# A change to a kernel

A Trainium2 kernel in raw Bass. Each change is traced through the code before it is run; then its result is given, and at the end why.

## The inputs

From the reference program:

~~~python
kernel_name = 'mk_xattn_ffn_d1_seqx_r8_4145a1'
~~~

The reference program's inputs, by name, type and shape:

~~~text
x: float32 [4, 256, 256]
ctx_512: float32 [4, 256, 64]
L0_xattn_Wq: float32 [64, 64]
L0_xattn_Wk: float32 [64, 64]
L0_xattn_gamma_raw: float32 []
L0_ffn_router_w: float32 [32, 256]
L0_ffn_router_b: float32 [32]
L0_ffn_gate_w: float32 [32, 192, 256]
L0_ffn_up_w: float32 [32, 192, 256]
L0_ffn_down_w: float32 [32, 256, 192]
L0_ffn_shared_gate_w: float32 [192, 256]
L0_ffn_shared_up_w: float32 [192, 256]
L0_ffn_shared_down_w: float32 [256, 192]
~~~

## The kernel

This version passes the check below. Parts that the changes do not touch are left out, as marked.

~~~python
import concourse.bass as bass
from concourse import mybir
from contextlib import ExitStack
P = 128
NB, N, H, DC = 4, 256, 256, 64
TOK = NB * N
NJ = TOK // P
E, I, TOPK = 32, 192, 4
KTH = int(N * 0.3)
EPS = 1e-5
ROUTE_SCALE = 1.8
SIM_SCALE = 1.0 / 16.0
KH = H // P
IC = I // 2
GU = 2 * I
XW = H + E
MAX_TILES = E + (TOK * TOPK - E) // P
UNROLL = 4
LEAD = 3
GROUPS = -(-MAX_TILES // UNROLL)
EARLY = (NB - 1) * 2
NCOL = 72
assert NCOL >= GROUPS * UNROLL + 2 + LEAD and NCOL % 4 == 0
ROWS = TOK + P
NEG = -3.0e38
WGRP = 4
def build(nc, x, ctx_t, wqk, gamma, router_w, router_b, w_gu, w_down, ws_gu, ws_down, out):
    f32, f16 = mybir.dt.float32, mybir.dt.float16
    i32, u32 = mybir.dt.int32, mybir.dt.uint32
    ALU = mybir.AluOpType
    ACT = mybir.ActivationFunctionType
    AX = mybir.AxisListType.X
    rows_dram = nc.dram_tensor("token_rows", (ROWS, XW), f32, kind="Internal").ap()
    acc_dram = [nc.dram_tensor(f"acc{a}", (ROWS, H), f32, kind="Internal").ap() for a in range(2)]
    ctx = ExitStack()
    with ctx:
        def sb(name, shape, dt=f32):
            return ctx.enter_context(nc.sbuf_tensor(name, shape, dt))
        def sem(name):
            return ctx.enter_context(nc.semaphore(name))
# ... lines 41 to 46 left out
        x_sb = sb("x_sb", [P, NJ, H])
        xg_sb = x_sb[:, 0:5, :].rearrange("p j h -> p (j h)")[:, 0:4 * XW].rearrange("p (u w) -> p u w", u=4)
        arena = sb("arena", [P, 3584 + 16 * NCOL])
        ctx_sb = arena[0:DC, 0:1024]
        qt_sb = arena[0:DC, 1024:2048]
        kt_sb = arena[0:DC, 2048:3072]
        s_sb = [wgu_sb[:, E - 1, 0:2 * N].rearrange("p (i n) -> p i n", i=2), arena[:, 3072:3584].rearrange("p (i n) -> p i n", i=2)]
        sig_sb = arena[:, 3584:4096].rearrange("p (i n) -> p i n", i=2)
        a_sb = arena[:, 4096:4608].rearrange("p (i n) -> p i n", i=2)
        onehot = arena[:, 0:512].bitcast(f16).rearrange("p (c e) -> p c e", e=E)
        prod = arena[:, 512:1536].rearrange("p (c e) -> p c e", e=E)
        slot_oh = arena[:, 1536:3584].bitcast(f16).rearrange("p (c s) -> p c s", s=P)
        tile_oh = arena[:, 3584:3584 + 16 * NCOL].bitcast(f16).rearrange("p (c t) -> p c t", t=NCOL)
        work_sb = sb("work_sb", [P, 2, N])
        wqk_sb = sb("wqk_sb", [DC, 2 * DC])
        xn_sb = sb("xn_sb", [P, 2, H])
        xt_sb = sb("xt_sb", [P, 2, KH * P])
        sg_sb = sb("sg_sb", [P, 2, I])
# ... lines 65 to 76 left out
        iota_h = sb("iota_h", [P, P], f16)
        pidx_i = sb("pidx_i", [P, NJ], i32)
        tok1 = sb("tok1", [P, NJ])
# ... lines 80 to 83 left out
        mv1 = sb("mv1", [P, NJ, 2])
        r1 = sb("r1", [P, 6, NJ])
        half = sb("half", [P, 1])
        st2 = sb("st2", [P, 2, 6])
        mv2 = sb("mv2", [P, 2, 2])
        r2 = sb("r2", [P, 5, 2])
# ... lines 90 to 94 left out
        ex = sb("ex", [P, NJ, TOPK])
        sm = sb("sm", [P, 3, NJ])
        rw = sb("rw", [P, NJ, TOPK])
        comb = sb("comb", [P, NJ, E])
        cnt_i = sb("cnt_i", [P, 2, E], i32)
        ntl = work_sb[:, 0, 0:4 * E].rearrange("p (n e) -> p n e", e=E)
        srank = work_sb[:, 1, :].rearrange("p (j e) -> p j e", e=E)
        sl_f = sb("sl_f", [P, NJ * TOPK])
        sl_i = work_sb[:, 0, 4 * E:4 * E + 3 * NJ * TOPK].bitcast(i32).rearrange("p (n c) -> p n c", n=3)
        sl_p = sb("sl_p", [P, 2, NJ * TOPK])
        ecol = sb("ecol", [P, 1])
        ediag = sb("ediag", [P, NCOL], f16)
        etile = sb("etile", [P, NCOL])
# ... lines 108 to 110 left out
        ring_row = sb("ring_row", [P, 2, 7], i32)
        groups_i = sb("groups_i", [P, 2], i32)
        zero_i = sb("zero_i", [P, 1], i32)
        wslot = sb("wslot", [P, UNROLL])
        pk = [ctx.enter_context(nc.psum_tensor(f"pk{n}", [P, 512], f32)) for n in range(8)]
        xnt_ps = [pk[4], pk[0]]
        l_ctx, l_x, l_gam, l_rt, l_ws = sem("l_ctx"), sem("l_x"), sem("l_gam"), sem("l_rt"), sem("l_ws")
        l_w = [sem(f"l_w{n}") for n in range(2 * E // WGRP)]
        c_pool, c_dve, c_ready = sem("c_pool"), sem("c_dve"), sem("c_ready")
        qk_mm, qk_ev = sem("qk_mm"), sem("qk_ev")
        sim_mm, sim_ev, sig_ev, masked = sem("sim_mm"), sem("sim_ev"), sem("sig_ev"), sem("masked")
        gam_rdy, st1_rdy, pre_rdy, pool_ch = sem("gam_rdy"), sem("st1_rdy"), sem("pre_rdy"), sem("pool_ch")
        chain_k = [sem(f"chain_k{i}") for i in range(2)]
# ... lines 124 to 127 left out
        sy_mm, sy_ev = sem("sy_mm"), sem("sy_ev")
        d_rows = [[sem(f"d_rows{b}{i}") for i in range(2)] for b in range(2)]
        d_acc = [sem(f"d_acc{i}") for i in range(2)]
        d_zero, d_comb = sem("d_zero"), sem("d_comb")
        v_rdy, ex_rdy, comb_rdy, oh_rdy, rank_mm = sem("v_rdy"), sem("ex_rdy"), sem("comb_rdy"), sem("oh_rdy"), sem("rank_mm")
        ed_rdy, et_mm, slots_rdy, rw_rdy, toh_rdy, tab_mm = (sem(n) for n in ("ed_rdy", "et_mm", "slots_rdy", "rw_rdy", "toh_rdy", "tab_mm"))
        tab_rdy = sem("tab_rdy")
        g_done = [sem(f"g_done{u}") for u in range(UNROLL)]
        row_cp = sem("row_cp")
        t_mm, t_ev, g_mm, g_silu, h_rdy = sem("t_mm"), sem("t_ev"), sem("g_mm"), sem("g_silu"), sem("h_rdy")
        ht_mm, ht_ev, y_mm, y_ev, w_rdy = sem("ht_mm"), sem("ht_ev"), sem("y_mm"), sem("y_ev"), sem("w_rdy")
        sc_done = [sem(f"sc_done{a}") for a in range(2)]
        issued = sem("issued")
        scattered, experts_end = sem("scattered"), sem("experts_end")
        f_ld = [sem(f"f_ld{c}") for c in range(NB)]
        f_add, f_st = sem("f_add"), sem("f_st")
        fin = wgu_sb[:, 0:6, :].rearrange("p e w -> p (e w)")[:, 0:2 * NJ * H].rearrange("p (a j h) -> p a j h", a=2, j=NJ)
        block = ctx.enter_context(nc.Block())
        @block.sync
        def _(sp):
            sp.dma_start(ctx_sb, ctx_t).then_inc(l_ctx, 16)
            sp.dma_start(wqk_sb[:, :], wqk).then_inc(l_ctx, 16)
            sp.dma_start(x_sb[:, :, :], x.rearrange("(j p) h -> p j h", p=P)).then_inc(l_x, 16)
            sp.dma_start(wsgu_sb[:, :], ws_gu).then_inc(l_ws, 16)
            sp.dma_start(wsd_sb[:, :], ws_down).then_inc(l_ws, 16)
            sp.wait_ge(c_ready, 1)
            sp.dma_start(rows_dram[TOK:ROWS, :], zero_sb).then_inc(d_zero, 16)
            for j in range(NJ):
                sp.dma_start(acc_dram[1][j * P:(j + 1) * P, :], gu_cp[:, 1, 0:H]).then_inc(d_zero, 16)
            for b in range(NB):
                for n in (2 * b, 2 * b + 1):
                    e0 = n * WGRP
                    if n == E // WGRP - 1:
                        sp.wait_ge(masked, 2 * NB - 2)
                    sp.dma_start(wgu_sb[:, e0:e0 + WGRP, :], w_gu[:, e0:e0 + WGRP, :]).then_inc(l_w[2 * n], 16)
                    sp.dma_start(wd_sb[:, e0:e0 + WGRP, :], w_down[:, e0:e0 + WGRP, :]).then_inc(l_w[2 * n + 1], 16)
                for i in range(2):
                    n = 2 * b + i
                    sp.wait_ge(xn_rdy, n + 1)
                    sp.dma_start(rows_dram[n * P:(n + 1) * P, 0:H], xn_of[b % 2][:, i, :]).then_inc(d_rows[b % 2][i], 16)
                for i in range(2):
                    n = 2 * b + i
                    sp.wait_ge(sy_ev, n + 1)
                    sp.dma_start(acc_dram[0][n * P:(n + 1) * P, :], x_sb[:, n, :]).then_inc(d_acc[i], 16)
            sp.wait_ge(scattered, 1)
            sp.wait_ge(experts_end, 1)
            for b in range(NB):
                for a in range(2):
                    sp.dma_start(fin[:, a, 2 * b:2 * b + 2, :],
                                 acc_dram[a][b * N:(b + 1) * N, :].rearrange("(j p) h -> p j h", p=P)).then_inc(f_ld[b], 16)
            for b in range(NB):
                sp.wait_ge(f_add, b + 1)
                sp.dma_start(out[b * N:(b + 1) * N, :].rearrange("(j p) h -> p j h", p=P),
                             fin[:, 0, 2 * b:2 * b + 2, :]).then_inc(f_st, 16)
            sp.wait_ge(f_st, 16 * NB)
        @block.gpsimd
        def _(pool):
            pool.memset(zero_sb, 0.0).then_inc(c_ready, 1)
            pool.memset(half[:, :], -0.5).then_inc(c_pool, 1)
            pool.memset(ident[:, :], 0.0).then_inc(c_pool, 1)
            pool.memset(ones_h[:, :], 1.0).then_inc(c_pool, 1)
            pool.memset(ones_f[:, :], 1.0).then_inc(c_pool, 1)
            pool.memset(zero_i[:, :], 0).then_inc(c_pool, 1)
            pool.iota(iota_i, [[1, P]], base=0, channel_multiplier=0).then_inc(c_pool, 1)
            pool.iota(pidx_i[:, :], [[P, NJ]], base=0, channel_multiplier=1).then_inc(c_pool, 1)
            pool.wait_ge(c_ready, 1)
            for a in range(2):
                pool.dma_start(acc_dram[a][TOK:ROWS, :], gu_cp[:, 1, 0:H]).then_inc(sc_done[a], 16)
            pool.wait_ge(c_pool, 7)
            pool.affine_select(out=ident[:, :], in_=ident[:, :], compare_op=ALU.not_equal, fill=1.0, base=0,
                               pattern=[[-1, P]], channel_multiplier=1).then_inc(c_pool, 1)
            pool.affine_select(out=before_h[:, :], in_=ones_h[:, :], compare_op=ALU.is_gt, fill=0.0, base=0,
                               pattern=[[1, P]], channel_multiplier=-1).then_inc(c_pool, 1)
            pool.tensor_copy(iota_f[:, :], iota_i).then_inc(c_pool, 1)
            pool.tensor_copy(iota_h[:, :], iota_i).then_inc(c_pool, 1)
            pool.tensor_copy(pidx[:, :], pidx_i[:, 0:1]).then_inc(c_pool, 1)
            pool.tensor_scalar(tok1[:, :], pidx_i[:, :], 1.0, None, ALU.add).then_inc(c_pool, 1)
            pool.tensor_scalar(pad_row[:, :], pidx_i[:, 0:1], float(TOK + 1), None, ALU.add).then_inc(c_pool, 1)
            pool.wait_ge(gam_rdy, 1)
            pool.tensor_scalar(gam[:, 2:3], gam[:, 1:2], -1.0, 1.0, ALU.mult, ALU.add).then_inc(c_pool, 1)
            pool.tensor_scalar(gam[:, 3:4], gam[:, 1:2], 0.5, None, ALU.mult).then_inc(c_pool, 1)
            pool.wait_ge(c_pool, 16)
            chain = [0]
            def link(ins):
                chain[0] += 1
                ins.then_inc(pool_ch, 1)
                pool.wait_ge(pool_ch, chain[0])
            def rstd(t, var, n):
                link(pool.tensor_scalar(t[:, 0, :], var, EPS, None, ALU.add))
                link(pool.tensor_tensor(out=t[:, 1, :], in0=t[:, 0, :], in1=half[:, 0:1].to_broadcast([P, n]), op=ALU.pow))
                link(pool.tensor_tensor(out=t[:, 2, :], in0=t[:, 1, :], in1=t[:, 1, :], op=ALU.mult))
                link(pool.tensor_tensor(out=t[:, 3, :], in0=t[:, 2, :], in1=t[:, 0, :], op=ALU.mult))
                link(pool.tensor_scalar(t[:, 2, :], t[:, 3, :], -0.5, 1.5, ALU.mult, ALU.add))
                link(pool.tensor_tensor(out=t[:, 1, :], in0=t[:, 1, :], in1=t[:, 2, :], op=ALU.mult))
            pool.wait_ge(st1_rdy, 1)
            rstd(r1, mv1[:, :, 1], NJ)
            link(pool.tensor_scalar(r1[:, 4, :], mv1[:, :, 0], -1.0, None, ALU.mult))
            link(pool.tensor_scalar(r1[:, 5, :], r1[:, 1, :], gam[:, 2:3], None, ALU.mult))
            link(pool.tensor_tensor(out=r1[:, 3, :], in0=r1[:, 5, :], in1=r1[:, 4, :], op=ALU.mult))
            link(pool.tensor_scalar(r1[:, 2, :], r1[:, 5, :], 1.0, None, ALU.add))
            for j in range(NJ):
                pool.tensor_scalar(x_sb[:, j, :], x_sb[:, j, :], r1[:, 2, j:j + 1], r1[:, 3, j:j + 1],
                                   ALU.mult, ALU.add).then_inc(pre_rdy, 1)
            for b in range(NB):
                pool.wait_ge(st2_rdy, b + 1)
                rstd(r2, mv2[:, :, 1], 2)
                link(pool.tensor_scalar(r2[:, 4, :], mv2[:, :, 0], -1.0, None, ALU.mult))
                for i in range(2):
                    if b > 1:
                        pool.wait_ge(xnt_mm, 2 * b - 3 + i)
                        pool.wait_ge(d_rows[b % 2][i], 16 * (b // 2))
                    pool.tensor_scalar(xn_of[b % 2][:, i, :], x_sb[:, 2 * b + i, :], r2[:, 4, i:i + 1], r2[:, 1, i:i + 1],
                                       ALU.add, ALU.mult).then_inc(xn_rdy, 1)
                for i in range(2):
                    n = 2 * b + i
# ... lines 243 to 245 left out
                    link(pool.tensor_tensor(out=h_sb[:, i, :], in0=gu_cp[:, i, 0:I], in1=sg_sb[:, i, :], op=ALU.mult))
                    pool.tensor_tensor(out=h_sb[:, i, :], in0=h_sb[:, i, :], in1=gu_cp[:, i, I:GU], op=ALU.mult).then_inc(sh_rdy, 1)
            oh = onehot.rearrange("p (j k) e -> p j k e", k=TOPK)
            part = xn_sb[:, :, :].rearrange("p i (j e) -> p i j e", e=E)
            def weighted(k, dst):
                return pool.tensor_tensor(out=dst, in0=oh[:, :, k, :], in1=rw[:, :, k:k + 1].to_broadcast([P, NJ, E]), op=ALU.mult)
            pool.wait_ge(rw_rdy, 1)
# ... lines 253 to 263 left out
            def gather(rows, u):
                pool.indirect_dma_start(xg_sb[:, u, :], None, rows_dram,
                                        bass.IndirectOffsetOnAxis(ap=rows.bitcast(u32), axis=0)).then_inc(g_done[u], 16)
            pool.wait_ge(d_zero, 16 * (NJ + 1))
            pool.wait_ge(d_comb, 16)
# ... lines 269 to 273 left out
            for t in range(LEAD + 2):
# ... lines 275 to 277 left out
                gather(slot_row[:, t:t + 1], t % UNROLL)
            pool.wait_ge(tab_rdy, 1)
            groups = pool.value_load(groups_i[0:1, 1:2], min_val=1, max_val=GROUPS)
            with pool.Fori(0, GROUPS) as g:
                with pool.If(g < groups):
                    for k in range(UNROLL):
                        h, v = k // 2, (k + 5) % UNROLL
                        if k % 2 == 0:
                            pool.wait_ge(t_mm, g * UNROLL + k + 3)
                            pool.tensor_tensor(out=ring_row[:, h, :], in0=slot_row[:, bass.ds(g * UNROLL + k, 7)],
                                               in1=zero_i[:, :].to_broadcast([P, 7]), op=ALU.add).then_inc(row_cp, 1)
                        pool.wait_ge(t_mm, g * UNROLL + k + 2)
                        pool.wait_ge(w_rdy, g * UNROLL + k + 2)
# ... lines 291 to 297 left out
                        pool.indirect_dma_start(acc_dram[k % 2],
                                                bass.IndirectOffsetOnAxis(ap=ring_row[:, h, k % 2:k % 2 + 1].bitcast(u32), axis=0),
                                                y_sb[:, k % 2, :], None, compute_op=ALU.add).then_inc(sc_done[k % 2], 16)
                        if k % 2:
                            pool.sem_clear(row_cp)
            for a in range(2):
                pool.wait_ge(sc_done[a], groups * (8 * UNROLL) + 16)
            pool.sem_inc(scattered, 1)
            for u in range(UNROLL):
                pool.wait_ge(g_done[u], groups * 16 + (32 if u == 0 else 16))
        @block.scalar
        def _(act):
            act.dma_start(gam[:, 0:1], gamma.to_broadcast([P, 1])).then_inc(l_gam, 16)
            act.dma_start(rw_sb[:, :], router_w).then_inc(l_rt, 16)
            act.dma_start(rb_sb[:, :], router_b.to_broadcast([P, E])).then_inc(l_rt, 16)
            act.wait_ge(l_gam, 16)
            act.activation(gam[:, 1:2], gam[:, 0:1], ACT.Sigmoid).then_inc(gam_rdy, 1)
            def qk_copy(hf):
                for m, dst in enumerate((qt_sb, kt_sb)):
                    act.wait_ge(qk_mm, 2 * hf + m + 1)
                    act.activation(dst[:, hf * 512:(hf + 1) * 512], pk[4 + 2 * hf + m][0:DC, :], ACT.Copy).then_inc(qk_ev, 1)
            def sim_copy(b):
                for i in range(2):
                    act.wait_ge(sim_mm, 2 * b + i + 1)
                    if b > 1:
                        act.wait_ge(masked, 2 * b - 3 + i)
                    act.activation(s_sb[b % 2][:, i, :], pk[1 + i][:, 0:N], ACT.Copy).then_inc(sim_ev, 1)
            def sim_sigmoid(b):
                for i in range(2):
                    if b:
                        act.wait_ge(masked, 2 * b - 1 + i)
                    act.activation(sig_sb[:, i, :], pk[1 + i][:, 0:N], ACT.Sigmoid, scale=SIM_SCALE).then_inc(sig_ev, 1)
            def shared_out(b):
                for i in range(2):
                    n = 2 * b + i
                    act.wait_ge(sht_mm, n + 1)
                    act.activation(ht_sb[:, i, :], pk[6 + i][0:IC, 0:2 * P], ACT.Copy).then_inc(sht_ev, 1)
                for i in range(2):
                    n = 2 * b + i
                    act.wait_ge(sy_mm, n + 1)
                    act.activation(x_sb[:, n, :], pk[6 + i][:, 2 * P:2 * P + H], ACT.Copy).then_inc(sy_ev, 1)
            qk_copy(0)
            sim_copy(0)
            sim_sigmoid(0)
            qk_copy(1)
            sim_copy(1)
            for b in range(NB):
                if b + 1 < NB:
                    sim_sigmoid(b + 1)
                if b + 2 < NB:
                    sim_copy(b + 2)
                if b:
                    shared_out(b - 1)
                for i in range(2):
                    n = 2 * b + i
                    act.wait_ge(xnt_mm, n + 1)
                    if n >= 2:
                        act.wait_ge(sgu_mm, n - 1)
                    act.activation(xt_sb[:, i, :], xnt_ps[i][:, 0:KH * P], ACT.Copy).then_inc(xnt_ev, 1)
                if b == 0:
                    act.wait_ge(d_zero, 16 * (NJ + 1))
                    for a in range(2):
                        act.wait_ge(sc_done[a], 16)
                for i in range(2):
                    n = 2 * b + i
                    act.wait_ge(sgu_mm, n + 1)
                    if n >= 2:
                        act.wait_ge(sh_rdy, n - 1)
                    act.activation(sg_sb[:, i, :], pk[6 + i][:, 0:I], ACT.Sigmoid)
                    act.activation(gu_cp[:, i, :], pk[6 + i][:, 0:GU], ACT.Copy).then_inc(sgu_ev, 1)
            act.wait_ge(v_rdy, 1)
            act.activation(ex[:, :, :], ex[:, :, :], ACT.Exp).then_inc(ex_rdy, 1)
            shared_out(NB - 1)
            act.wait_ge(comb_rdy, 1)
            act.dma_start(rows_dram[0:TOK, H:XW].rearrange("(j p) e -> p j e", p=P), comb[:, :, :]).then_inc(d_comb, 16)
            act.preload_act_table(ACT.Silu)
            for t in range(2):
                act.wait_ge(g_mm, t + 1)
                act.activation(sg_sb[:, t, :], pk[2 + t][:, 0:I], ACT.Silu).then_inc(g_silu, 1)
            act.wait_ge(ht_mm, 1)
            act.activation(ht_sb[:, 0, :], pk[4][0:IC, 0:2 * P], ACT.Copy).then_inc(ht_ev, 1)
            act.sem_inc(y_ev, 1)
            groups = act.value_load(groups_i[0:1, 1:2], min_val=1, max_val=GROUPS)
            with act.Fori(0, GROUPS) as g:
                with act.If(g < groups):
                    for k in range(UNROLL):
# ... lines 384 to 386 left out
                        act.wait_ge(ht_mm, g * UNROLL + k + 2)
                        act.activation(ht_sb[:, (k + 1) % 2, :], pk[4 + (k + 1) % 2][0:IC, 0:2 * P], ACT.Copy).then_inc(ht_ev, 1)
                        act.wait_ge(y_mm, g * UNROLL + k + 1)
                        act.wait_ge(w_rdy, g * UNROLL + k + 1)
                        if k < 2:
                            act.wait_ge(sc_done[k % 2], g * (8 * UNROLL) + 16)
                        else:
                            act.wait_ge(sc_done[k % 2], g * (8 * UNROLL) + 32)
                        act.activation(y_sb[:, k % 2, :], pk[6 + k % 2][:, 0:H], ACT.Copy, scale=wslot[:, k:k + 1]).then_inc(y_ev, 1)
        @block.vector
        def _(dve):
            dve.wait_ge(l_x, 16)
            for j in range(NJ):
                last = dve.bn_stats(st1[:, j, :], x_sb[:, j, :])
            last.then_inc(dve_ch, 1)
            dve.wait_ge(dve_ch, 1)
            for j in range(NJ):
                last = dve.bn_aggr(mv1[:, j, :], st1[:, j, :])
            last.then_inc(st1_rdy, 1)
            chain = [1]
            count = [0, 0]
            def link(ins):
                chain[0] += 1
                ins.then_inc(dve_ch, 1)
                dve.wait_ge(dve_ch, chain[0])
            def step(i, make):
                if count[i]:
                    dve.wait_ge(chain_k[i], count[i])
                count[i] += 1
                make().then_inc(chain_k[i], 1)
            def x1(b):
                dve.wait_ge(at_mm, b + 1)
                dve.wait_ge(pre_rdy, 2 * b + 2)
                dve.wait_ge(c_pool, 16)
                for i in range(2):
                    j = 2 * b + i
# ... lines 423 to 435 left out
            def router(b):
                dve.wait_ge(lg_mm, 2 * b + 2)
                dve.wait_ge(l_rt, 32)
                chain[0] += 1
                dve.tensor_tensor(out=lg_sb[:, :, :], in0=pk[5][:, 0:2 * E].rearrange("p (i e) -> p i e", i=2),
# ... lines 441 to 452 left out
            for b in range(NB):
# ... lines 454 to 473 left out
                for i in range(2):
# ... lines 475 to 478 left out
                    dve.scalar_tensor_tensor(out=a_sb[:, i, :], in0=s_sb[b % 2][:, i, :], scalar=m8[:, i, kth:kth + 1],
                                             in1=sig_sb[:, i, :], op0=ALU.is_ge, op1=ALU.mult).then_inc(masked, 1)
            def one_hots(j0, j1):
                n = j1 - j0
                link(dve.tensor_copy(idx_f[:, j0:j1, :], i8[:, j0:j1, 0:TOPK]))
                iota_b = iota_f[:, 0:E].rearrange("p (o e) -> p o e", o=1).to_broadcast([P, n * TOPK, E])
                idx_b = idx_f[:, j0:j1, :].rearrange("p j k -> p (j k)").rearrange("p (c o) -> p c o", o=1).to_broadcast([P, n * TOPK, E])
                dve.tensor_tensor(out=onehot[:, j0 * TOPK:j1 * TOPK, :], in0=iota_b, in1=idx_b, op=ALU.is_equal).then_inc(oh_rdy, 1)
            def ranks(j0, j1, rank_ps):
                n, c0, c1 = j1 - j0, j0 * TOPK, j1 * TOPK
                rank_b = rank_ps.rearrange("p (j o e) -> p j o e", o=1, e=E).to_broadcast([P, n, TOPK, E])
                link(dve.tensor_tensor(out=prod[:, c0:c1, :].rearrange("p (j k) e -> p j k e", k=TOPK),
                                       in0=onehot[:, c0:c1, :].rearrange("p (j k) e -> p j k e", k=TOPK), in1=rank_b, op=ALU.mult))
                link(dve.reduce_sum(sl_f[:, c0:c1], prod[:, c0:c1, :], axis=AX))
                link(dve.tensor_copy(sl_i[:, 0, c0:c1], sl_f[:, c0:c1]))
                dve.tensor_scalar(sl_i[:, 1, c0:c1], sl_i[:, 0, c0:c1], P - 1, None, ALU.bitwise_and)
                link(dve.tensor_scalar(sl_i[:, 2, c0:c1], sl_i[:, 0, c0:c1], 7, None, ALU.logical_shift_right))
                link(dve.tensor_copy(sl_p[:, :, c0:c1], sl_i[:, 1:3, c0:c1]))
            def slot_one_hots(c0, c1):
                for c in range(c0, c1):
                    dve.tensor_scalar(slot_oh[:, c, :], iota_h[:, :], sl_p[:, 0, c:c + 1], None, ALU.is_equal)
            dve.wait_ge(lg_ev, NB - 1)
            one_hots(0, EARLY)
            dve.wait_ge(masked, 2 * NB)
            x1(NB - 1)
            dve.wait_ge(rank_mm, 1)
            ranks(0, EARLY, pk[1][:, 0:EARLY * E])
# ... lines 506 to 509 left out
            dve.tensor_tensor(out=ex[:, :, :], in0=v8[:, :, 0:TOPK], in1=v8[:, :, 0:1].to_broadcast([P, NJ, TOPK]),
                              op=ALU.subtract).then_inc(v_rdy, 1)
            slot_one_hots(16, EARLY * TOPK)
            dve.wait_ge(rank_mm, 2)
            late_ps = pk[2][:, 0:(NJ - EARLY + 1) * E]
            link(dve.tensor_scalar(cnt_i[:, 0, :], late_ps[:, (NJ - EARLY) * E:], float(P - 1), None, ALU.add))
            link(dve.tensor_scalar(cnt_i[:, 1, :], cnt_i[:, 0, :], 7, None, ALU.logical_shift_right))
            link(dve.tensor_copy(ntl[:, 0, :], cnt_i[:, 1, :]))
            link(dve.tensor_tensor_scan(ntl[:, 1, :], ones_f[:, :], ntl[:, 0, :], 0.0, ALU.mult, ALU.add))
            link(dve.tensor_tensor(out=ntl[:, 2, :], in0=ntl[:, 1, :], in1=ntl[:, 0, :], op=ALU.subtract))
            ranks(EARLY, NJ, late_ps[:, 0:(NJ - EARLY) * E])
            dve.wait_ge(ex_rdy, 1)
            link(dve.reduce_sum(sm[:, 0, :], ex[:, :, :], axis=AX))
            link(dve.reciprocal(sm[:, 1, :], sm[:, 0, :]))
            link(dve.tensor_scalar(sm[:, 2, :], sm[:, 1, :], ROUTE_SCALE, None, ALU.mult))
            dve.tensor_tensor(out=rw[:, :, :], in0=ex[:, :, :],
                              in1=sm[:, 2, :].rearrange("p (j o) -> p j o", o=1).to_broadcast([P, NJ, TOPK]), op=ALU.mult).then_inc(rw_rdy, 1)
            first_b = ntl[:, 2, :].rearrange("p (o e) -> p o e", o=1).to_broadcast([P, NJ * TOPK, E])
            link(dve.tensor_tensor(out=prod, in0=onehot, in1=first_b, op=ALU.mult))
            link(dve.reduce_sum(sl_f[:, :], prod, axis=AX))
            link(dve.tensor_tensor(out=sl_p[:, 1, :], in0=sl_p[:, 1, :], in1=sl_f[:, :], op=ALU.add))
            slot_one_hots(EARLY * TOPK, NJ * TOPK)
            for c in range(NJ * TOPK):
                last = dve.tensor_scalar(tile_oh[:, c, :], iota_h[:, 0:NCOL], sl_p[:, 1, c:c + 1],
                                         tok1[:, c // TOPK:c // TOPK + 1], ALU.is_equal, ALU.mult)
                if c % 8 == 7:
                    last.then_inc(toh_rdy, 1)
            link(dve.tensor_scalar(srank[:, 0, :], ntl[:, 1, :], pidx[:, 0:1], 0.0, ALU.is_le, ALU.add, accum_out=ecol[:, :]))
            dve.tensor_scalar(ediag[:, :], ident[:, 0:NCOL], ecol[:, 0:1], None, ALU.mult).then_inc(ed_rdy, 1)
            link(dve.tensor_scalar(groups_i[:, 0:1], ntl[:, 1, E - 1:E], float(UNROLL - 1), None, ALU.add))
            dve.tensor_scalar(groups_i[:, 1:2], groups_i[:, 0:1], 2, None, ALU.logical_shift_right)
# ... lines 541 to 545 left out
            dve.tensor_copy(etile[:, :], pk[5][:, 0:NCOL])
            dve.tensor_scalar(etile_i[:, :], pk[5][:, 0:NCOL], float(E - 1), None, ALU.min).then_inc(tab_rdy, 1)
            def weights_of(expert_col, u):
                dve.scalar_tensor_tensor(out=srank[:, u, :], in0=iota_f[:, 0:E], scalar=expert_col,
                                         in1=xg_sb[:, u, H:XW], op0=ALU.is_equal, op1=ALU.mult,
                                         accum_out=wslot[:, u:u + 1]).then_inc(w_rdy, 1)
            def rows_out(k):
                dve.tensor_copy(xt_sb[:, k % 2, :], pk[k % 2][:, 0:KH * P]).then_inc(t_ev, 1)
            def gated(k):
                dve.tensor_tensor(out=h_sb[:, k % 2, :], in0=pk[2 + k % 2][:, I:GU], in1=sg_sb[:, k % 2, :],
                                  op=ALU.mult).then_inc(h_rdy, 1)
            dve.wait_ge(tab_rdy, 1)
            dve.wait_ge(sgu_mm, 2 * NB)
            dve.wait_ge(sht_mm, 2 * NB)
# ... lines 560 to 581 left out
                dve.wait_ge(f_ld[b], 32)
                dve.tensor_tensor(out=fin[:, 0, 2 * b:2 * b + 2, :], in0=fin[:, 0, 2 * b:2 * b + 2, :],
                                  in1=fin[:, 1, 2 * b:2 * b + 2, :], op=ALU.add).then_inc(f_add, 1)
        @block.tensor
        def _(pe):
            pe.wait_ge(l_ctx, 32)
            def qk(hf):
                for m in range(2):
                    pe.matmul(pk[4 + 2 * hf + m][0:DC, :], wqk_sb[:, m * DC:(m + 1) * DC], ctx_sb[:, hf * 512:(hf + 1) * 512],
                              start=True, stop=True).then_inc(qk_mm, 1)
            def sims(b):
                pe.wait_ge(qk_ev, 2 * (b // 2) + 2)
                for i in range(2):
                    if b:
                        pe.wait_ge(sig_ev, 2 * b - 1 + i)
                    r0 = (2 * b + i) * P
                    pe.matmul(pk[1 + i][:, 0:N], qt_sb[:, r0:r0 + P], kt_sb[:, b * N:(b + 1) * N],
                              start=True, stop=True).then_inc(sim_mm, 1)
            def shared_out(b):
                for i in range(2):
                    pe.wait_ge(sh_rdy, 2 * b + i + 1)
                    pe.wait_ge(sgu_ev, 2 * b + i + 1)
                    for c in range(2):
                        last = pe.transpose(pk[6 + i][0:IC, c * P:(c + 1) * P], h_sb[:, i, c * IC:(c + 1) * IC], ident[:, :])
                    last.then_inc(sht_mm, 1)
                for i in range(2):
                    n = 2 * b + i
                    pe.wait_ge(sht_ev, n + 1)
                    for c in range(2):
                        pe.matmul(pk[6 + i][:, 2 * P:2 * P + H], ht_sb[:, i, c * P:(c + 1) * P], wsd_sb[:, c * H:(c + 1) * H],
                                  start=c == 0, stop=False)
                    pe.matmul(pk[6 + i][:, 2 * P:2 * P + H], ident[:, :], x_sb[:, n, :], start=False, stop=True).then_inc(sy_mm, 1)
            oh = onehot.rearrange("p (j k) e -> p j k e", k=TOPK)
            def ranks_early():
# ... lines 616 to 625 left out
                for j in range(EARLY):
                    for k in range(TOPK):
                        pe.matmul(pk[2][:, 0:(NJ - EARLY + 1) * E].rearrange("p (m e) -> p m e", e=E), ones_h[:, :],
                                  oh[:, j:j + 1, k, :].to_broadcast([P, NJ - EARLY + 1, E]), start=(j == 0 and k == 0), stop=False,
                                  skip_group_check=True)
            qk(0)
            sims(0)
            qk(1)
            sims(1)
            pe.wait_ge(c_pool, 16)
            for b in range(NB):
                pe.wait_ge(masked, 2 * b + 2)
                if b:
                    pe.wait_ge(st2_rdy, b)
                for i in range(2):
                    o = pk[3][:, i * N:(i + 1) * N]
# ... lines 642 to 660 left out
                if b:
                    pe.wait_ge(lg_ev, b)
                pe.wait_ge(l_rt, 32)
                for i in range(2):
                    pe.wait_ge(xnt_ev, 2 * b + i + 1)
# ... lines 666 to 668 left out
                    last.then_inc(lg_mm, 1)
                pe.wait_ge(l_ws, 32)
                for i in range(2):
                    n = 2 * b + i
# ... lines 673 to 685 left out
                                     oh[:, EARLY + j:EARLY + j + 1, k, :].to_broadcast([P, late - j, E]), start=False,
                                     stop=(j == late - 1 and k == TOPK - 1), skip_group_check=True)
            last.then_inc(rank_mm, 1)
            shared_out(NB - 1)
            for c in range(NJ * TOPK):
                if c % 8 == 0:
                    pe.wait_ge(toh_rdy, c // 8 + 1)
                last = pe.matmul(pk[3][:, 0:NCOL], slot_oh[:, c, :], tile_oh[:, c, :], start=c == 0, stop=c == NJ * TOPK - 1)
            last.then_inc(tab_mm, 1)
            pe.wait_ge(ed_rdy, 1)
            pe.matmul(pk[5][:, 0:NCOL], ones_h[:, :], ediag[:, :], start=True, stop=True).then_inc(et_mm, 1)
            for s in l_w:
                pe.wait_ge(s, 16)
            def rows_t(k, u):
                for c in range(KH):
                    last = pe.transpose(pk[k % 2][:, c * P:(c + 1) * P], xg_sb[:, u, c * P:(c + 1) * P], ident[:, :])
                last.then_inc(t_mm, 1)
            def gate_up(k, e):
                for c in range(KH):
                    last = pe.matmul(pk[2 + k % 2][:, 0:GU], xt_sb[:, k % 2, c * P:(c + 1) * P],
                                     wgu_sb[:, bass.ds(e, 1), c * GU:(c + 1) * GU], start=c == 0, stop=c == KH - 1)
                last.then_inc(g_mm, 1)
            def h_t(k):
                for c in range(2):
                    last = pe.transpose(pk[4 + k % 2][0:IC, c * P:(c + 1) * P], h_sb[:, k % 2, c * IC:(c + 1) * IC], ident[:, :])
                last.then_inc(ht_mm, 1)
            def down(k, e):
                for c in range(2):
                    last = pe.matmul(pk[6 + k % 2][:, 0:H], ht_sb[:, k % 2, c * P:(c + 1) * P],
                                     wd_sb[:, bass.ds(e, 1), c * H:(c + 1) * H], start=c == 0, stop=c == 1)
                last.then_inc(y_mm, 1)
            def expert(t):
                return pe.value_load(etile_i[0:1, t:t + 1] if isinstance(t, int) else etile_i[0:1, bass.ds(t, 1)], min_val=0, max_val=E - 1)
            pe.wait_ge(tab_rdy, 1)
            pe.wait_ge(sy_ev, 2 * NB)
            groups = pe.value_load(groups_i[0:1, 1:2], min_val=1, max_val=GROUPS)
            pe.wait_ge(g_done[0], 16)
            rows_t(0, 0)
            for t in range(2):
                e_up = expert(t)
                pe.wait_ge(t_ev, t + 1)
                gate_up(t, e_up)
                pe.wait_ge(g_done[t + 1], 16)
                rows_t(t + 1, t + 1)
            pe.wait_ge(h_rdy, 1)
            h_t(0)
# ... lines 732 to 748 left out
def kernel(x, ctx_512, L0_xattn_Wq, L0_xattn_Wk, L0_xattn_gamma_raw, L0_ffn_router_w, L0_ffn_router_b,
# ... lines 750 to 754 left out
    def chunks(w, k):
        return np.ascontiguousarray(w.T.reshape(-1, k, w.shape[0]).transpose(1, 0, 2).reshape(k, -1))
# ... lines 757 to 773 left out
    args = [nc.dram_tensor(n, a.shape, mb.dt.from_np(a.dtype), kind="ExternalInput").ap() for n, a in arrays.items()]
    out = nc.dram_tensor("out_dram", (TOK, H), mb.dt.float32, kind="ExternalOutput").ap()
# ... lines 776 to 779 left out
~~~

## The check

Each version is built for the chip and then run in the instruction-level simulator with its race detector on. The run must end, and the outputs must be finite and agree with the reference within bounds. A version can fail by a data race, a semaphore race, a deadlock, NaN or inf, wrong values, a read of memory that it has not written, or a refusal by the build. The simulator fills memory that was never written with NaN and refuses most reads of bytes that still belong to an earlier tile. The race detector takes semaphore waits and drains, with what follows from them, as order. Queue order serves between TensorE's matmuls and transposes, except in the row-tile case below; on another engine it does not order a compute instruction's write after an earlier compute instruction's read, whatever the distance. It also counts as data races, when nothing orders them, two engines on one PSUM bank and 32-partition quadrant, reads included; two matmuls from different row tiles of one tiling mode into one bank and quadrant; and two Pool instructions in which different Q7 cores both read or both write the same 16 partitions, the cores being counted from each operand's start partition. A wait on an engine's compute instruction covers its earlier compute instructions. Most reads of SBUF or PSUM bytes last written under another tensor's name are refused, padding included.

## Change 1, to the kernel above

~~~diff
--- before.py
+++ after.py
@@ -55,6 +55,7 @@
         a_sb = arena[:, 4096:4608].rearrange("p (i n) -> p i n", i=2)
         onehot = arena[:, 0:512].bitcast(f16).rearrange("p (c e) -> p c e", e=E)
         prod = arena[:, 512:1536].rearrange("p (c e) -> p c e", e=E)
+        prod_h = arena[:, 512:1024].bitcast(f16).rearrange("p (c e) -> p c e", e=E)
         slot_oh = arena[:, 1536:3584].bitcast(f16).rearrange("p (c s) -> p c s", s=P)
         tile_oh = arena[:, 3584:3584 + 16 * NCOL].bitcast(f16).rearrange("p (c t) -> p c t", t=NCOL)
         work_sb = sb("work_sb", [P, 2, N])
@@ -98,6 +99,7 @@
         comb = sb("comb", [P, NJ, E])
         cnt_i = sb("cnt_i", [P, 2, E], i32)
         ntl = work_sb[:, 0, 0:4 * E].rearrange("p (n e) -> p n e", e=E)
+        first_h = ntl[:, 2, 0:E // 2].bitcast(f16)
         srank = work_sb[:, 1, :].rearrange("p (j e) -> p j e", e=E)
         sl_f = sb("sl_f", [P, NJ * TOPK])
         sl_i = work_sb[:, 0, 4 * E:4 * E + 3 * NJ * TOPK].bitcast(i32).rearrange("p (n c) -> p n c", n=3)
@@ -114,7 +116,8 @@
         wslot = sb("wslot", [P, UNROLL])
         pk = [ctx.enter_context(nc.psum_tensor(f"pk{n}", [P, 512], f32)) for n in range(8)]
         xnt_ps = [pk[4], pk[0]]
-        l_ctx, l_x, l_gam, l_rt, l_ws = sem("l_ctx"), sem("l_x"), sem("l_gam"), sem("l_rt"), sem("l_ws")
+        l_ctx, l_gam, l_rt, l_ws = sem("l_ctx"), sem("l_gam"), sem("l_rt"), sem("l_ws")
+        l_x = [sem(f"l_x{hf}") for hf in range(2)]
         l_w = [sem(f"l_w{n}") for n in range(2 * E // WGRP)]
         c_pool, c_dve, c_ready = sem("c_pool"), sem("c_dve"), sem("c_ready")
         qk_mm, qk_ev = sem("qk_mm"), sem("qk_ev")
@@ -131,7 +134,7 @@
         d_zero, d_comb = sem("d_zero"), sem("d_comb")
         v_rdy, ex_rdy, comb_rdy, oh_rdy, rank_mm = sem("v_rdy"), sem("ex_rdy"), sem("comb_rdy"), sem("oh_rdy"), sem("rank_mm")
         ed_rdy, et_mm, slots_rdy, rw_rdy, toh_rdy, tab_mm = (sem(n) for n in ("ed_rdy", "et_mm", "slots_rdy", "rw_rdy", "toh_rdy", "tab_mm"))
-        tab_rdy = sem("tab_rdy")
+        tab_rdy, soh_rdy, tok_rdy = sem("tab_rdy"), sem("soh_rdy"), sem("tok_rdy")
         g_done = [sem(f"g_done{u}") for u in range(UNROLL)]
         row_cp = sem("row_cp")
         t_mm, t_ev, g_mm, g_silu, h_rdy = sem("t_mm"), sem("t_ev"), sem("g_mm"), sem("g_silu"), sem("h_rdy")
@@ -147,7 +150,6 @@
         def _(sp):
             sp.dma_start(ctx_sb, ctx_t).then_inc(l_ctx, 16)
             sp.dma_start(wqk_sb[:, :], wqk).then_inc(l_ctx, 16)
-            sp.dma_start(x_sb[:, :, :], x.rearrange("(j p) h -> p j h", p=P)).then_inc(l_x, 16)
             sp.dma_start(wsgu_sb[:, :], ws_gu).then_inc(l_ws, 16)
             sp.dma_start(wsd_sb[:, :], ws_down).then_inc(l_ws, 16)
             sp.wait_ge(c_ready, 1)
@@ -169,10 +171,10 @@
                     n = 2 * b + i
                     sp.wait_ge(sy_ev, n + 1)
                     sp.dma_start(acc_dram[0][n * P:(n + 1) * P, :], x_sb[:, n, :]).then_inc(d_acc[i], 16)
-            sp.wait_ge(scattered, 1)
             sp.wait_ge(experts_end, 1)
-            for b in range(NB):
-                for a in range(2):
+            for a in range(2):
+                sp.wait_ge(scattered, a + 1)
+                for b in range(NB):
                     sp.dma_start(fin[:, a, 2 * b:2 * b + 2, :],
                                  acc_dram[a][b * N:(b + 1) * N, :].rearrange("(j p) h -> p j h", p=P)).then_inc(f_ld[b], 16)
             for b in range(NB):
@@ -212,16 +214,16 @@
                 chain[0] += 1
                 ins.then_inc(pool_ch, 1)
                 pool.wait_ge(pool_ch, chain[0])
-            def rstd(t, var, n):
+            def rstd(t, mean, var, n):
                 link(pool.tensor_scalar(t[:, 0, :], var, EPS, None, ALU.add))
+                pool.tensor_scalar(t[:, 4, :], mean, -1.0, None, ALU.mult)
                 link(pool.tensor_tensor(out=t[:, 1, :], in0=t[:, 0, :], in1=half[:, 0:1].to_broadcast([P, n]), op=ALU.pow))
                 link(pool.tensor_tensor(out=t[:, 2, :], in0=t[:, 1, :], in1=t[:, 1, :], op=ALU.mult))
                 link(pool.tensor_tensor(out=t[:, 3, :], in0=t[:, 2, :], in1=t[:, 0, :], op=ALU.mult))
                 link(pool.tensor_scalar(t[:, 2, :], t[:, 3, :], -0.5, 1.5, ALU.mult, ALU.add))
                 link(pool.tensor_tensor(out=t[:, 1, :], in0=t[:, 1, :], in1=t[:, 2, :], op=ALU.mult))
             pool.wait_ge(st1_rdy, 1)
-            rstd(r1, mv1[:, :, 1], NJ)
-            link(pool.tensor_scalar(r1[:, 4, :], mv1[:, :, 0], -1.0, None, ALU.mult))
+            rstd(r1, mv1[:, :, 0], mv1[:, :, 1], NJ)
             link(pool.tensor_scalar(r1[:, 5, :], r1[:, 1, :], gam[:, 2:3], None, ALU.mult))
             link(pool.tensor_tensor(out=r1[:, 3, :], in0=r1[:, 5, :], in1=r1[:, 4, :], op=ALU.mult))
             link(pool.tensor_scalar(r1[:, 2, :], r1[:, 5, :], 1.0, None, ALU.add))
@@ -230,8 +232,7 @@
                                    ALU.mult, ALU.add).then_inc(pre_rdy, 1)
             for b in range(NB):
                 pool.wait_ge(st2_rdy, b + 1)
-                rstd(r2, mv2[:, :, 1], 2)
-                link(pool.tensor_scalar(r2[:, 4, :], mv2[:, :, 0], -1.0, None, ALU.mult))
+                rstd(r2, mv2[:, :, 0], mv2[:, :, 1], 2)
                 for i in range(2):
                     if b > 1:
                         pool.wait_ge(xnt_mm, 2 * b - 3 + i)
@@ -302,20 +303,23 @@
                             pool.sem_clear(row_cp)
             for a in range(2):
                 pool.wait_ge(sc_done[a], groups * (8 * UNROLL) + 16)
-            pool.sem_inc(scattered, 1)
+                pool.sem_inc(scattered, 1)
             for u in range(UNROLL):
                 pool.wait_ge(g_done[u], groups * 16 + (32 if u == 0 else 16))
         @block.scalar
         def _(act):
+            for hf in range(2):
+                j0 = hf * NJ // 2
+                act.dma_start(x_sb[:, j0:j0 + NJ // 2, :], x[j0 * P:(j0 + NJ // 2) * P, :].rearrange("(j p) h -> p j h", p=P)).then_inc(l_x[hf], 16)
             act.dma_start(gam[:, 0:1], gamma.to_broadcast([P, 1])).then_inc(l_gam, 16)
             act.dma_start(rw_sb[:, :], router_w).then_inc(l_rt, 16)
             act.dma_start(rb_sb[:, :], router_b.to_broadcast([P, E])).then_inc(l_rt, 16)
             act.wait_ge(l_gam, 16)
             act.activation(gam[:, 1:2], gam[:, 0:1], ACT.Sigmoid).then_inc(gam_rdy, 1)
-            def qk_copy(hf):
+            def qk_copy(b):
                 for m, dst in enumerate((qt_sb, kt_sb)):
-                    act.wait_ge(qk_mm, 2 * hf + m + 1)
-                    act.activation(dst[:, hf * 512:(hf + 1) * 512], pk[4 + 2 * hf + m][0:DC, :], ACT.Copy).then_inc(qk_ev, 1)
+                    act.wait_ge(qk_mm, 2 * b + m + 1)
+                    act.activation(dst[:, b * N:(b + 1) * N], pk[4 + b][0:DC, m * N:(m + 1) * N], ACT.Copy).then_inc(qk_ev, 1)
             def sim_copy(b):
                 for i in range(2):
                     act.wait_ge(sim_mm, 2 * b + i + 1)
@@ -337,10 +341,12 @@
                     act.wait_ge(sy_mm, n + 1)
                     act.activation(x_sb[:, n, :], pk[6 + i][:, 2 * P:2 * P + H], ACT.Copy).then_inc(sy_ev, 1)
             qk_copy(0)
+            qk_copy(1)
             sim_copy(0)
             sim_sigmoid(0)
-            qk_copy(1)
             sim_copy(1)
+            qk_copy(2)
+            qk_copy(3)
             for b in range(NB):
                 if b + 1 < NB:
                     sim_sigmoid(b + 1)
@@ -367,7 +373,15 @@
                     act.activation(gu_cp[:, i, :], pk[6 + i][:, 0:GU], ACT.Copy).then_inc(sgu_ev, 1)
             act.wait_ge(v_rdy, 1)
             act.activation(ex[:, :, :], ex[:, :, :], ACT.Exp).then_inc(ex_rdy, 1)
+            def token_numbers(j0, j1):
+                act.wait_ge(c_pool, 16)
+                for j in range(j0, j1):
+                    act.wait_ge(soh_rdy, j + 1)
+                    tile = slot_oh[:, j * TOPK:(j + 1) * TOPK, :]
+                    act.activation(tile, tile, ACT.Copy, scale=tok1[:, j:j + 1]).then_inc(tok_rdy, 1)
+            token_numbers(0, EARLY)
             shared_out(NB - 1)
+            token_numbers(EARLY, NJ)
             act.wait_ge(comb_rdy, 1)
             act.dma_start(rows_dram[0:TOK, H:XW].rearrange("(j p) e -> p j e", p=P), comb[:, :, :]).then_inc(d_comb, 16)
             act.preload_act_table(ACT.Silu)
@@ -395,8 +409,9 @@
                         act.activation(y_sb[:, k % 2, :], pk[6 + k % 2][:, 0:H], ACT.Copy, scale=wslot[:, k:k + 1]).then_inc(y_ev, 1)
         @block.vector
         def _(dve):
-            dve.wait_ge(l_x, 16)
             for j in range(NJ):
+                if j % (NJ // 2) == 0:
+                    dve.wait_ge(l_x[j // (NJ // 2)], 16)
                 last = dve.bn_stats(st1[:, j, :], x_sb[:, j, :])
             last.then_inc(dve_ch, 1)
             dve.wait_ge(dve_ch, 1)
@@ -496,7 +511,9 @@
                 link(dve.tensor_copy(sl_p[:, :, c0:c1], sl_i[:, 1:3, c0:c1]))
             def slot_one_hots(c0, c1):
                 for c in range(c0, c1):
-                    dve.tensor_scalar(slot_oh[:, c, :], iota_h[:, :], sl_p[:, 0, c:c + 1], None, ALU.is_equal)
+                    last = dve.tensor_scalar(slot_oh[:, c, :], iota_h[:, :], sl_p[:, 0, c:c + 1], None, ALU.is_equal)
+                    if c % TOPK == TOPK - 1:
+                        last.then_inc(soh_rdy, 1)
             dve.wait_ge(lg_ev, NB - 1)
             one_hots(0, EARLY)
             dve.wait_ge(masked, 2 * NB)
@@ -516,7 +533,7 @@
             link(dve.tensor_scalar(cnt_i[:, 1, :], cnt_i[:, 0, :], 7, None, ALU.logical_shift_right))
             link(dve.tensor_copy(ntl[:, 0, :], cnt_i[:, 1, :]))
             link(dve.tensor_tensor_scan(ntl[:, 1, :], ones_f[:, :], ntl[:, 0, :], 0.0, ALU.mult, ALU.add))
-            link(dve.tensor_tensor(out=ntl[:, 2, :], in0=ntl[:, 1, :], in1=ntl[:, 0, :], op=ALU.subtract))
+            link(dve.tensor_tensor(out=first_h, in0=ntl[:, 1, :], in1=ntl[:, 0, :], op=ALU.subtract))
             ranks(EARLY, NJ, late_ps[:, 0:(NJ - EARLY) * E])
             dve.wait_ge(ex_rdy, 1)
             link(dve.reduce_sum(sm[:, 0, :], ex[:, :, :], axis=AX))
@@ -524,14 +541,13 @@
             link(dve.tensor_scalar(sm[:, 2, :], sm[:, 1, :], ROUTE_SCALE, None, ALU.mult))
             dve.tensor_tensor(out=rw[:, :, :], in0=ex[:, :, :],
                               in1=sm[:, 2, :].rearrange("p (j o) -> p j o", o=1).to_broadcast([P, NJ, TOPK]), op=ALU.mult).then_inc(rw_rdy, 1)
-            first_b = ntl[:, 2, :].rearrange("p (o e) -> p o e", o=1).to_broadcast([P, NJ * TOPK, E])
-            link(dve.tensor_tensor(out=prod, in0=onehot, in1=first_b, op=ALU.mult))
-            link(dve.reduce_sum(sl_f[:, :], prod, axis=AX))
+            first_b = first_h.rearrange("p (o e) -> p o e", o=1).to_broadcast([P, NJ * TOPK, E])
+            link(dve.tensor_tensor(out=prod_h, in0=onehot, in1=first_b, op=ALU.mult))
+            link(dve.reduce_sum(sl_f[:, :], prod_h, axis=AX))
             link(dve.tensor_tensor(out=sl_p[:, 1, :], in0=sl_p[:, 1, :], in1=sl_f[:, :], op=ALU.add))
             slot_one_hots(EARLY * TOPK, NJ * TOPK)
             for c in range(NJ * TOPK):
-                last = dve.tensor_scalar(tile_oh[:, c, :], iota_h[:, 0:NCOL], sl_p[:, 1, c:c + 1],
-                                         tok1[:, c // TOPK:c // TOPK + 1], ALU.is_equal, ALU.mult)
+                last = dve.tensor_scalar(tile_oh[:, c, :], iota_h[:, 0:NCOL], sl_p[:, 1, c:c + 1], None, ALU.is_equal)
                 if c % 8 == 7:
                     last.then_inc(toh_rdy, 1)
             link(dve.tensor_scalar(srank[:, 0, :], ntl[:, 1, :], pidx[:, 0:1], 0.0, ALU.is_le, ALU.add, accum_out=ecol[:, :]))
@@ -585,12 +601,12 @@
         @block.tensor
         def _(pe):
             pe.wait_ge(l_ctx, 32)
-            def qk(hf):
+            def qk(b):
                 for m in range(2):
-                    pe.matmul(pk[4 + 2 * hf + m][0:DC, :], wqk_sb[:, m * DC:(m + 1) * DC], ctx_sb[:, hf * 512:(hf + 1) * 512],
+                    pe.matmul(pk[4 + b][0:DC, m * N:(m + 1) * N], wqk_sb[:, m * DC:(m + 1) * DC], ctx_sb[:, b * N:(b + 1) * N],
                               start=True, stop=True).then_inc(qk_mm, 1)
             def sims(b):
-                pe.wait_ge(qk_ev, 2 * (b // 2) + 2)
+                pe.wait_ge(qk_ev, 2 * b + 2)
                 for i in range(2):
                     if b:
                         pe.wait_ge(sig_ev, 2 * b - 1 + i)
@@ -629,9 +645,11 @@
                                   oh[:, j:j + 1, k, :].to_broadcast([P, NJ - EARLY + 1, E]), start=(j == 0 and k == 0), stop=False,
                                   skip_group_check=True)
             qk(0)
+            qk(1)
             sims(0)
-            qk(1)
             sims(1)
+            qk(2)
+            qk(3)
             pe.wait_ge(c_pool, 16)
             for b in range(NB):
                 pe.wait_ge(masked, 2 * b + 2)
@@ -689,6 +707,7 @@
             shared_out(NB - 1)
             for c in range(NJ * TOPK):
                 if c % 8 == 0:
+                    pe.wait_ge(tok_rdy, c // TOPK + 2)
                     pe.wait_ge(toh_rdy, c // 8 + 1)
                 last = pe.matmul(pk[3][:, 0:NCOL], slot_oh[:, c, :], tile_oh[:, c, :], start=c == 0, stop=c == NJ * TOPK - 1)
             last.then_inc(tab_mm, 1)
@@ -719,10 +738,11 @@
             pe.wait_ge(tab_rdy, 1)
             pe.wait_ge(sy_ev, 2 * NB)
             groups = pe.value_load(groups_i[0:1, 1:2], min_val=1, max_val=GROUPS)
+            e_first = [expert(t) for t in range(2)]
             pe.wait_ge(g_done[0], 16)
             rows_t(0, 0)
             for t in range(2):
-                e_up = expert(t)
+                e_up = e_first[t]
                 pe.wait_ge(t_ev, t + 1)
                 gate_up(t, e_up)
                 pe.wait_ge(g_done[t + 1], 16)
~~~

### Trace

1. Hunks in order.
- `prod_h` is an fp16 view of arena 512:1024. `first_h` is an fp16 view of the first 16 words of `ntl[:, 2]`.
- `l_x` becomes two semaphores; `soh_rdy` and `tok_rdy` are new.
- The sync queue loses the `x` load, and its final loads are reordered with `a` outermost, each waiting on `scattered` at `a + 1`.
- `rstd` takes a mean and writes row 4 early, unlinked.
- Pool increments `scattered` inside the loop over `a`.
- ScalarE loads `x_sb` in halves. `qk_copy` goes per batch, reading `pk[4 + b][0:DC, m * N:(m + 1) * N]`. The order of the early calls changes.
- ScalarE gains `token_numbers`, scaling `slot_oh` in place by `tok1`.
- VectorE waits on `l_x` by half, `slot_one_hots` increments `soh_rdy`, the first-tile product becomes fp16, and `tile_oh` loses its multiply.
- TensorE: `qk(b)` writes two halves of one bank, `sims(b)` waits for `2 * b + 2`, the call order changes, a `tok_rdy` wait is added, and `e_first` is loaded early.

2. `x` load in halves. With hf=0, j0=0, rows 0:512 fill j 0..3; with hf=1, j0=4, rows 512:1024 fill j 4..7. VectorE waits on `l_x[0]` at j=0 and `l_x[1]` at j=4, each for 16. Each semaphore has one DMA, so the full count means its data has landed. Pool's in-place change of `x_sb` follows `st1_rdy`, which follows all the statistics. This closes.

3. Projections. Which banks are used? For b=0, m=0 the matmul writes `pk[4][0:64, 0:256]`, with `qk_mm` reaching 1. For m=1 it writes `pk[4][0:64, 256:512]`, with `qk_mm` reaching 2. For b=1 the bank is pk[5] with counts 3 and 4; b=2 uses pk[6] with 5 and 6; b=3 uses pk[7] with 7 and 8. Before the change, each m had a bank of its own, `pk[4 + 2 * hf + m]`.

The reader is `act.wait_ge(qk_mm, 2 * b + m + 1)`. For b=0, m=0 that waits for 1, and then ScalarE reads `pk[4][0:64, 0:256]`. Does anything order that read against the second matmul, which writes columns 256:512 of the same bank on the same partitions 0..63? A wait for 1 covers only the first matmul.

ScalarE's earlier waits are `l_gam` alone, which TensorE does not touch. In the other direction, TensorE goes from the first matmul straight to the second, with only `pe.wait_ge(l_ctx, 32)` in front of both. So the second write and the first read are unordered, in the bank pk[4], quadrants 0 and 1.

The columns are disjoint, but the Trainium skill's PSUM page states that a TensorE write and a ScalarE access in one bank and quadrant collide even at disjoint columns, and advises guarding by bank and quadrant rather than by address. The check counts this as a data race.

4. Could a late ScalarE excuse it? ScalarE first issues five DMAs, waits for gamma and runs a Sigmoid, so in time the second matmul may have finished by then. The order taken by the detector is that of the waits, and no wait demands 2 before the first read. For b=1 the read waits for 3 while the second write is count 4; b=2 waits for 5 against 6; b=3 waits for 7 against 8. Each has the same gap. In b=1, ScalarE has already waited for 2 in `qk_copy(0)`, which does not cover count 4. In b=2 and b=3 it has passed waits on `sim_mm` for `sims(0)` and `sims(1)`, which TensorE issues before `qk(2)`, so these cover nothing of it either. The finding stands for all four batches.

5. Does the second `start=True` harm values? It clears bits, not data, and neither half accumulates, so the numbers stay right.

6. Deadlock in the new order? TensorE: qk(0), qk(1), sims(0) needing `qk_ev` 2, sims(1) needing 4 and `sig_ev` 1 and 2, then qk(2) and qk(3). ScalarE: two copies (reaching 4), `sim_copy(0)`, `sim_sigmoid(0)` (giving `sig_ev` 1 and 2), `sim_copy(1)`, then copies 2 and 3. Every wait has its producer earlier.

7. `rstd` early row 4. Its reader, `r1[:, 3, :]`, comes after later links, and a wait on a later Pool instruction covers the earlier one. For the next batch, the write to `r2[:, 4, :]` follows the first link, which covers the previous batch's normalisation reading that row. Ordered.

8. `scattered`: sync loads a=0 after 1, which Pool gives after waiting on `sc_done[0]`, and a=1 after 2. `f_ld[b]` receives 32 in all, and VectorE waits for 32. `experts_end` is waited for first, before `fin` overlays the weights. This closes.

9. Token numbers. `soh_rdy` rises once per four columns, 8 in all if `slot_one_hots(0, 16)` is in the left-out lines 506 to 509. ScalarE waits for j+1, and each tile's four columns are written before it. TensorE at c=0 waits for `tok_rdy` 2, at c=8 for 4, at c=24 for 8; columns 0..7 are tiles 0 and 1. Values up to 1024 are exact in fp16, and `tile_oh` is now 0 or 1, so the product is unchanged. `token_numbers(EARLY, NJ)` needs VectorE past `rank_mm` 2 and `ex_rdy`, and the latter is incremented earlier on ScalarE. No cycle shows.

10. fp16 first tiles. `first_h` spans 32 fp16 values over 16 words. Counts are at most MAX_TILES = 63 by 32 + (4096 - 32) // 128, exact in fp16. `prod_h` is written under arena before the reduce, which lands in fp32 `sl_f`; both steps are linked.

11. `e_first` reads `etile_i` after `tab_rdy` on TensorE; two registers are held across the two gate-ups. The last VectorE instruction behind `tab_rdy` writes that row, so the load is ordered.

12. Weighing. The other places close on printed lines, apart from the left-out call in step 9. The first fault met is in the opening projections: ScalarE's read of pk[4] columns 0:256 after `qk_mm` 1, against TensorE's unordered write of columns 256:512 in that bank and those quadrants. It holds by the wait graph on every schedule, so the forecast is a data race reported as a PSUM bank conflict.

Verdict before the run: it fails with a data race (chance of passing: 4 in 100).

### Result

The version failed with a data race.

~~~text
PsumBankConflict: PSUM bank conflict (core 0): Activation READ(pk4) and the earlier PE WRITE(pk4) both use PSUM bank 4, partitions 0-31, and nothing orders them: the earlier instruction is PE instruction #2 and engine Activation is only synchronized with PE instructions through #1.
Prior Instruction I-1424 :  PE Matmult out=[dt.float32@pk4_set+256:[[512, 64], [1, 256]]] in=[dt.float32@arena_set:[[4736, 64], [1, 256]], dt.float32@wqk_sb_set+64:[[128, 64], [1, 64]]] start_tensor_calc=True stop_tensor_calc=True tile_size=(64, 64) tile_position=(0, 0)  update:S[qk_mm]++1
Current Instruction I-476 : ACT Activation wait:S[qk_mm]>=1 out=[dt.float32@arena_set+1024:[[4736, 64], [1, 256]]] in=[dt.float32@pk4_set:[[512, 64], [1, 256]], 0, 1, 0] func=ActivationFunctionType.Copy  update:S[qk_ev]++1
~~~

## Trying a fix

Step 3 found this: the read of pk4 columns 0:256 waits for qk_mm 1, while PE instruction #2 writes pk4 from +256 in that bank. The repair must make both copies of a batch wait for its second matmul, count 2 * b + 2, for all four banks.

~~~diff
--- before.py
+++ after.py
@@ -319,5 +319,5 @@
             def qk_copy(b):
                 for m, dst in enumerate((qt_sb, kt_sb)):
-                    act.wait_ge(qk_mm, 2 * b + m + 1)
+                    act.wait_ge(qk_mm, 2 * b + 2)
                     act.activation(dst[:, b * N:(b + 1) * N], pk[4 + b][0:DC, m * N:(m + 1) * N], ACT.Copy).then_inc(qk_ev, 1)
             def sim_copy(b):
~~~

Both matmuls of a batch now precede either copy, and no later projection returns to that bank. TensorE issues both without waiting on ScalarE between them, so the higher count adds no cycle: the four batches reach 2, 4, 6 and 8. The next writers of these banks follow masked or xnt_ev, which lie behind the copies. The risk left is a second fault in the later parts, above all the left-out call of slot_one_hots. Chance of passing: 86 in 100.

The patched version passed the check.

The run confirms the repair in the simulator; the patched version was not run on a chip. The patch cures the fault and keeps the shared banks. It gives up only the overlap of a batch's first copy with its second projection. The forecast's remark on the banks' next writers rests partly on left-out lines. No printed line shows another place to mend. No hunk was tested alone.

## Why change 1 failed

The deciding rule is in the Trainium skill's PSUM page and in the check: two engines on one bank and quadrant must be ordered, whichever columns they touch. Before the change, `pk[4 + 2 * hf + m]` gave each projection its own bank, so a wait for its own matmul was enough. The page reports hardware errors and wrong data where such accesses overlap in time, so a chip is exposed; not run.

The trace in hindsight. Step 3 decided it, and the run bore it out. Step 4 extended the gap to batches 1 to 3; the failing run stopped before it could show those, and the one changed line mends them too.

Step 9 rested on the left-out lines 506 to 509 for `slot_one_hots(0, 16)`, and said so. The patched version changes only the `qk_mm` wait and passes, so in the simulator the doubts weighed in steps 2 and 5 to 11 are settled for the version as a whole.

To carry over. When two matmul outputs that had a PSUM bank each are packed into one bank and share a 32-partition quadrant there, recheck every semaphore count of their readers: on another engine, a read of one half must also be ordered against the write of the other half.
